# A change to a kernel

A Trainium2 kernel in Tile for eight cores. Each change is traced through the code before it is run; then its result is given, and at the end why.

## The inputs

From the reference program:

~~~python
kernel_name = 'mk_macaron_d1_jaxref_r8_e4ce5d'
~~~

The reference program's inputs, by name, type and shape, before any split over the cores:

~~~text
L0_attn_x: bfloat16 [2, 512, 256]
L0_attn_ln1_g: bfloat16 [256]
L0_attn_ln1_b: bfloat16 [256]
L0_attn_ln2_g: bfloat16 [256]
L0_attn_ln2_b: bfloat16 [256]
L0_attn_tm_decay: bfloat16 [256]
L0_attn_tm_first: bfloat16 [256]
L0_attn_tm_mk: bfloat16 [1, 1, 256]
L0_attn_tm_mv: bfloat16 [1, 1, 256]
L0_attn_tm_mr: bfloat16 [1, 1, 256]
L0_attn_Wk: bfloat16 [256, 256]
L0_attn_Wv: bfloat16 [256, 256]
L0_attn_Wr: bfloat16 [256, 256]
L0_attn_Wo: bfloat16 [256, 256]
L0_attn_cm_mk: bfloat16 [1, 1, 256]
L0_attn_cm_mr: bfloat16 [1, 1, 256]
L0_attn_Wkey: bfloat16 [1024, 256]
L0_attn_Wval: bfloat16 [256, 1024]
L0_attn_Wcr: bfloat16 [256, 256]
L0_ffn_router_w: bfloat16 [8, 256]
L0_ffn_shared_gate: bfloat16 [176, 256]
L0_ffn_shared_up: bfloat16 [176, 256]
L0_ffn_shared_down: bfloat16 [256, 176]
L0_ffn_w_gate: bfloat16 [8, 176, 256]
L0_ffn_w_up: bfloat16 [8, 176, 256]
L0_ffn_w_down: bfloat16 [8, 256, 176]
~~~

## The kernel

This version passes the check below.

~~~python
import concourse.bass as bass
from concourse import mybir
from concourse.libnrt import PhysicalAddress, get_dma_mask_from_physical, logical_to_physical_core_id
BF = mybir.dt.bfloat16
F32 = mybir.dt.float32
ALU = mybir.AluOpType
ACT = mybir.ActivationFunctionType
EPS = 1e-5
NT = 130
T1 = 129
LN_SET = "abs_reciprocal_sqrt_and_small"
EXP_SET = "exp_and_others"
def input_shard_spec():
    one = (("core_a", "core_b", "hbm"), None, None)
    return {"L0_ffn_w_down": one, "L0_ffn_w_up": one}
def kernel(tc, ins, outs):
    nc = tc.nc
    out = outs[0]
    with (
        tc.sbuf_pool(name="sb", bufs=1) as sb,
        tc.tile_pool(name="pT", bufs=3, space=bass.MemoryType.PSUM) as ppT,
        tc.tile_pool(name="pG", bufs=2, space=bass.MemoryType.PSUM) as ppG,
        tc.tile_pool(name="pU", bufs=2, space=bass.MemoryType.PSUM) as ppU,
        tc.tile_pool(name="pA", bufs=1, space=bass.MemoryType.PSUM) as ppA,
    ):
        _emit(tc, nc, ins, out, sb, ppT, ppG, ppU, ppA)
def _emit(tc, nc, ins, out, sb, ppT, ppG, ppU, ppA):
    every = [sb.tile(s, BF, name=f"every{i}")[:] for i, s in enumerate(([128, 4, 256], [64, 4, 256], [64, 4, 256]))]
    with tc.manual_schedule():
        _compute(tc, nc, ins, out, every, sb, ppT, ppG, ppU, ppA)
def _compute(tc, nc, ins, out, every, sb, ppT, ppG, ppU, ppA):
    V, S, P, PE, SP = nc.vector, nc.scalar, nc.gpsimd, nc.tensor, nc.sync
    x_rows = ins["L0_attn_x"].rearrange("b t h -> (b t) h")
    def T(shape, name, dt=F32):
        return sb.tile(shape, dt, name=name)
    idf = T([128, 128], "idf")
    idb = T([128, 128], "idb", BF)
    wg_n = T([128, 11, 256], "wg_n", BF)
    wu_n = T([88, 2, 256], "wu_n", BF)
    wuT = T([128, 8, 16, 11, 2], "wuT", BF)
    wd_n = T([128, 2, 176], "wd_n", BF)
    wdT = T([128, 11, 256], "wdT", BF)
    sg_n = T([88, 2, 256], "sg_n", BF)
    su_n = T([88, 2, 256], "su_n", BF)
    sd_n = T([128, 2, 176], "sd_n", BF)
    xn = T([128, 2, 256], "xn", BF)
    hm = T([128, 1], "hm")
    rw_n = T([8, 256], "rw_n", BF)
    wg_dr = ins["L0_ffn_w_gate"].rearrange("e i h -> (e i) h").rearrange("(p n) h -> p n h", n=11)
    pid = SP.partition_id()
    S.preload_act_table_set(LN_SET)
    V.memset(xn[:, 1, :], 0.0)
    P.memset(idf[:], 1.0)
    P.affine_select(out=idf[:], in_=idf[:], pattern=[[-1, 128]], compare_op=ALU.is_equal, fill=0.0, base=0, channel_multiplier=1)
    gather = tc.collective(replica_groups=[list(range(8))], shared_outs=[wuT[:], wdT[:], *every], sems=5)
    cc = gather.__enter__()
    P.dma_start(out=rw_n[:], in_=ins["L0_ffn_router_w"][:])
    P.dma_start(out=wg_n[:, 7:11], in_=wg_dr[:, 7:11])
    S.dma_start(out=wu_n[:], in_=ins["L0_ffn_w_up"].rearrange("o (k p) h -> p (o k) h", k=2))
    S.dma_start(out=wd_n[:], in_=ins["L0_ffn_w_down"].rearrange("e (p c) i -> p (e c) i", c=2))
    S.dma_start(out=wg_n[:, 0:3], in_=wg_dr[:, 0:3])
    SP.dma_start(out=xn[:, 0, :], in_=x_rows[bass.ds(pid * 128, 128), :])
    SP.dma_start(out=xn[0:2, 1, :], in_=x_rows[bass.ds((pid * 128 + 1022) % 1024, 2), :])
    SP.dma_start(out=wg_n[:, 3:7], in_=wg_dr[:, 3:7])
    PN = ["ln1_g", "ln1_b", "ln2_g", "ln2_b", "tm_mk", "tm_mv", "tm_mr", "cm_mk", "cm_mr"]
    NP = len(PN)
    pr = T([NP, 256], "pr", BF)
    for i, k in enumerate(PN):
        a = ins["L0_attn_" + k]
        SP.dma_start(out=pr[i : i + 1, :], in_=a.rearrange("a b h -> (a b) h") if len(a.shape) == 3 else a[:].unsqueeze(0))
    tfr = T([1, 256], "tfr", BF)
    SP.dma_start(out=tfr[:], in_=ins["L0_attn_tm_first"][:].unsqueeze(0))
    sq_n, sqT = {}, {}
    for k in ("Wk", "Wr", "Wv", "Wo", "Wcr"):
        sq_n[k] = T([128, 2, 256], "n_" + k, BF)
        sqT[k] = T([128, 2, 128, 2], k + "T", BF)
    key_n = T([128, 8, 256], "key_n", BF)
    val_n = T([128, 2, 1024], "val_n", BF)
    for k in ("Wk", "Wr", "Wv", "Wo"):
        SP.dma_start(out=sq_n[k][:], in_=ins["L0_attn_" + k].rearrange("(p c) h -> p c h", c=2))
    SP.dma_start(out=key_n[:], in_=ins["L0_attn_Wkey"].rearrange("(p n) h -> p n h", n=8))
    SP.dma_start(out=sq_n["Wcr"][:], in_=ins["L0_attn_Wcr"].rearrange("(p c) h -> p c h", c=2))
    SP.dma_start(out=val_n[:], in_=ins["L0_attn_Wval"].rearrange("(p c) i -> p c i", c=2))
    wz = T([128, 256], "wz", BF)
    V.memset(wz[:], 0.0)
    epsc = T([128, 2], "epsc")
    V.memset(epsc[:, 0:1], EPS)
    V.memset(epsc[:, 1:2], EPS * EPS)
    ones = T([128, 128], "ones", BF)
    V.memset(ones[:], 1.0 / 256)
    one_r = T([1, T1], "one_r", BF)
    V.memset(one_r[:], 1.0)
    V.tensor_copy(out=idb[:], in_=idf[:])
    hmt = T([128, 8], "hmt")
    V.memset(hmt[:], 1.0)
    V.memset(hmt[:, 0::4], 0.0)
    vpid = V.partition_id()
    V.tensor_copy(out=hm[:], in_=hmt[:, bass.ds(vpid, 1)])
    def keep_warm(k, pool=ppT, tag="T"):
        w = pool.tile([128, 256], F32, name="warm", tag=tag)
        for i in range(k):
            PE.matmul(w[:], lhsT=wz[:, 0:128], rhs=wz[:], start=True, stop=True)
    def evac(eng, dst, src, scale=None):
        if eng is V:
            if scale is None:
                V.tensor_copy(out=dst, in_=src)
            else:
                V.tensor_scalar(out=dst, in0=src, scalar1=scale, scalar2=None, op0=ALU.mult)
        else:
            S.activation(out=dst, in_=src, func=ACT.Copy, scale=1.0 if scale is None else scale)
    wgT = T([128, 11, 128, 2], "wgT", BF)
    wuo = T([128, 176, 2], "wuo", BF)
    sT = T([128, 4, 88, 2], "sT", BF)
    sdT = T([88, 2, 2, 128], "sdT", BF)
    wdo = T([128, 2, 2, 88], "wdo", BF)
    wds = T([88, 2, 256], "wds", BF)
    keyT = T([128, 8, 128, 2], "keyT", BF)
    valT = T([128, 4, 2, 128, 2], "valT", BF)
    def words(ap):
        return ap.bitcast(F32)
    def t_w(nats, dst, eng, rows=128, pool=ppT, tag="T"):
        ps = pool.tile([128, 4, 128], F32, name="psW", tag=tag)
        for i, nat in enumerate(nats):
            PE.transpose(out=ps[:, i, 0:rows], in_=nat, identity=idf[0:rows, 0:rows])
        return lambda: evac(eng, dst, ps[:, 0 : len(nats), 0:rows])
    def flat(a):
        return words(a.rearrange("p n q c -> p n (q c)"))
    def t_gu(nat, dst, n0, n1, eng):
        return t_w([words(nat[:, n, :]) for n in range(n0, n1)], flat(dst[:, n0:n1]), eng)
    def t_sh(eng):
        return t_w([words(nat[:, n, :]) for nat in (sg_n, su_n) for n in range(2)], flat(sT[:]), eng, 88)
    def t_down():
        for c in range(2):
            V.tensor_copy(out=wdo[:, c].rearrange("p k (j n) -> p k j n", n=11), in_=wd_n[:, c].rearrange("p (j k n) -> p k j n", k=2, n=11))
        ps = ppG.tile([88, 2, 256], BF, name="psD", tag="G")
        for k in range(2):
            for c in range(2):
                PE.transpose(out=ps[:, k, c * 128 : (c + 1) * 128], in_=wdo[:, c, k, :], identity=idb[:])
        return lambda: evac(S, wds[:], ps[:], scale=0.25)
    def t_up():
        ps = ppA.tile([128, 2, 88], F32, name="psU", tag="a0")
        for k in range(2):
            PE.transpose(out=ps[:, k, :], in_=words(wu_n[:, k, :]), identity=idf[0:88, 0:88])
        S.activation(out=words(wuo[:].rearrange("p i c -> p (i c)")), in_=ps[:].rearrange("p k i -> p (k i)"), func=ACT.Copy)
    def send_up():
        inc = cc.remote_dma_broadcast_einops(wuT[:].rearrange("p e j n c -> p e (j n c)"), wuo[:].rearrange("p i c -> p (i c)"), remote_sem=cc.sems[1], repeat="R p f -> S p R f")
        cc.wait_inc(cc.sems[1], inc, acquire=[wuT[:]])
    def send_down():
        inc = 0
        for k in range(2):
            inc += cc.remote_dma_broadcast_einops(wdT[k::2], wds[:, k, :], remote_sem=cc.sems[0], repeat="R (j n) f -> S (R j) n f", sizes={"n": 11})
        cc.wait_inc(cc.sems[0], inc, acquire=[wdT[:]])
    def t_sd(eng):
        ps = ppT.tile([128, 8, 128], BF, name="psT", tag="T")
        for n in range(2):
            for c in range(2):
                PE.transpose(out=ps[0:88, n * 2 + c, :], in_=sd_n[:, c, n::2], identity=idb[:])
        return lambda: evac(eng, sdT[:].rearrange("p n c q -> p (n c) q"), ps[0:88, 0:4, :], scale=0.25)
    def down_w(n):
        return wdT[:, n, :] if n < 11 else sdT[:, n - 11].rearrange("p c q -> p (c q)")
    def t_sq(k, eng):
        return t_w([words(sq_n[k][:, n, :]) for n in range(2)], flat(sqT[k][:]), eng)
    def t_key(h, eng):
        return t_w([words(key_n[:, n, :]) for n in range(h * 4, h * 4 + 4)], flat(keyT[:, h * 4 : h * 4 + 4]), eng)
    def t_val(h, eng):
        nats = [words(val_n[:, c, :])[:, m::4] for m in (2 * h, 2 * h + 1) for c in range(2)]
        return t_w(nats, flat(valT[:, 2 * h : 2 * h + 2].rearrange("p m c q e -> p (m c) q e")), eng)
    hid1 = T([128, 13, NT], "hid1", BF)
    hid2 = T([128, 13, 128], "hid2", BF)
    tnh = T([128, 13, NT], "tnh", BF)
    class Hidden:
        def __init__(self, n0, n1, z, t, hid):
            self.n0, self.n1, self.z, self.t, self.hid = n0, n1, z, t, hid
            self.p = 88 if n0 >= 11 else 128
        def w(self, up, n):
            if n >= 11:
                return sT[:, 2 * up + n - 11]
            if up:
                return wuT[:, :, :, n, :].rearrange("p e j c -> p (e j) c")
            return wgT[:, n]
        def mm(self, up):
            pool, tag = (ppU, "U") if up else (ppG, "G")
            ps = pool.tile([128, 512 // self.t, self.t], F32, name="up" if up else "gp", tag=tag)
            for n in range(self.n0, self.n1):
                for c in range(2):
                    PE.matmul(ps[0 : self.p, n - self.n0, :], lhsT=self.w(up, n)[:, :, c], rhs=self.z(c), start=(n == self.n0 and c == 0), stop=(n == self.n1 - 1 and c == 1), skip_group_check=True)
            return ps[0 : self.p, 0 : self.n1 - self.n0, :]
        def gate(self):
            self.g = self.mm(0)
        def up(self):
            self.u = self.mm(1)
        def tanh(self):
            self.th = tnh[0 : self.p, self.n0 : self.n1, 0 : self.t]
            S.activation(out=self.th, in_=self.g, func=ACT.Tanh, scale=0.5)
        def glu(self):
            self.hd = self.hid[0 : self.p, self.n0 : self.n1, :]
            V.scalar_tensor_tensor(out=self.hd, in0=self.th, scalar=1.0, in1=self.u, op0=ALU.add, op1=ALU.mult)
        def comb(self, cc, eng):
            eng.tensor_tensor(out=self.hd, in0=self.hd, in1=cc.unsqueeze(1).to_broadcast([128, self.n1 - self.n0, self.t]), op=ALU.mult)
    st = T([128, 2, 6], "st")
    mv = T([128, 2, 2], "mv")
    r0 = T([128, 2], "r0")
    m256 = T([128, 2], "m256")
    zt = T([128, 2, 256], "zt", BF)
    id2 = T([128, 128], "id2", BF)
    rwb = T([128, 8, 2], "rwb", BF)
    xT = T([128, NT, 2], "xT", BF)
    zb1 = T([128, NT, 2], "zb1", BF)
    GR = ((0, 128, slice(2, NT)), (1, 2, slice(0, 2)))
    def t_x(nat, name):
        ps = ppA.tile([128, NT], F32, name=name, tag="a0")
        for g, k, cols in GR:
            PE.transpose(out=ps[:, cols], in_=words(nat[0:k, g, :]), identity=idf[0:k, 0:k])
        return ps[:]
    def rsqrt(r, var):
        S.activation(out=r, in_=var, func=ACT.Abs_reciprocal_sqrt, bias=epsc[:, 0:1])
    keep_warm(11)
    t_up()
    send_up()
    P.dma_start(out=sg_n[:], in_=ins["L0_ffn_shared_gate"].rearrange("(p n) h -> p n h", n=2))
    P.dma_start(out=su_n[:], in_=ins["L0_ffn_shared_up"].rearrange("(p n) h -> p n h", n=2))
    e_d = t_down()
    P.dma_start(out=sd_n[:], in_=ins["L0_ffn_shared_down"].rearrange("(p c) i -> p c i", c=2))
    keep_warm(3)
    xps = t_x(xn, "xps")
    for g in (0, 1):
        V.bn_stats(out=st[:, g, :], in_=xn[:, g, :])
    for g in (0, 1):
        V.bn_aggr(out=mv[:, g, :], in_=st[:, g, :])
    rsqrt(r0[:], mv[:, :, 1])
    e_g0 = t_gu(wg_n, wgT, 0, 3, S)
    V.tensor_copy(out=words(xT[:].rearrange("p t c -> p (t c)")), in_=xps)
    V.tensor_scalar(out=m256[:], in0=mv[:, :, 0], scalar1=-256.0, scalar2=None, op0=ALU.mult)
    e_g0()
    e_d()
    S.preload_act_table_set(EXP_SET)
    rps = ppU.tile([128, 8], F32, name="rps", tag="U")
    PE.transpose(out=rps[:], in_=words(rw_n[:]), identity=idf[0:8, 0:8])
    e_g1 = t_gu(wg_n, wgT, 3, 7, V)
    keep_warm(1)
    for g in (0, 1):
        V.tensor_scalar(out=zt[:, g, :], in0=xn[:, g, :], scalar1=mv[:, g, 0:1], scalar2=r0[:, g : g + 1], op0=ALU.subtract, op1=ALU.mult)
    V.tensor_copy(out=words(rwb[:].rearrange("p e c -> p (e c)")), in_=rps[:])
    P.tensor_scalar(out=id2[:], in0=idb[:], scalar1=2.0, scalar2=None, op0=ALU.mult)
    send_down()
    zps = t_x(zt, "zps")
    e_g2 = t_gu(wg_n, wgT, 7, 11, S)
    V.tensor_copy(out=words(zb1[:].rearrange("p t c -> p (t c)")), in_=zps)
    e_g1()
    def bcast8(a, p, gs):
        return a.to_broadcast([p, gs, 8])
    H = [Hidden(n0, n1, lambda c: zb1[:, :, c], NT, hid1) for n0, n1 in ((0, 3), (3, 6), (6, 9), (9, 11), (11, 13))]
    lc = T([128, 2, 8], "lc")
    mx = T([128, 2, 8], "mx")
    ls = T([128, 2, 8], "ls")
    sl = T([128, 2, 8], "sl")
    ex = T([128, 2, 8], "ex")
    sm = T([128, 2], "sm")
    H[0].gate()
    H[0].tanh()
    e_g2()
    lg1 = ppU.tile([128, 3, 8], F32, name="lg1", tag="U")
    for c in range(2):
        PE.matmul(lg1[:, 2, :], lhsT=ones[:], rhs=rwb[:, :, c], start=(c == 0), stop=False, skip_group_check=True)
    for g in range(2):
        for c in range(2):
            PE.matmul(lg1[:, g, :], lhsT=xT[:, 2 - 2 * g : NT - 2 * g, c], rhs=rwb[:, :, c], start=False, stop=(g == 1 and c == 1), skip_group_check=True)
    for g in range(2):
        V.tensor_scalar(out=lc[:, g, :], in0=lg1[:, 2, :], scalar1=m256[:, g : g + 1], scalar2=None, op0=ALU.mult)
    V.tensor_tensor(out=lc[:], in0=lc[:], in1=lg1[:, 0:2, :], op=ALU.add)
    H[1].gate()
    H[1].tanh()
    for g in range(2):
        V.max(out=mx[:, g, :], in_=lc[:, g, :])
    H[0].up()
    V.tensor_tensor(out=ls[:], in0=lc[:], in1=bcast8(mx[:, :, 0:1], 128, 2), op=ALU.subtract)
    V.tensor_tensor(out=sl[:], in0=lc[:], in1=bcast8(mx[:, :, 1:2], 128, 2), op=ALU.is_ge)
    H[0].glu()
    H[1].up()
    for g in range(2):
        S.activation(out=ex[:, g, :], in_=ls[:, g, :], func=ACT.Exp, scale=r0[:, g : g + 1], accum_out=sm[:, g : g + 1])
    H[2].gate()
    H[2].tanh()
    H[1].glu()
    e_s = t_sh(S)
    e_s()
    V.reciprocal(out=sm[:], in_=sm[:])
    V.tensor_tensor(out=ex[:], in0=ex[:], in1=sl[:], op=ALU.mult)
    cb1 = T([128, 2, 8, 16], "cb1", BF)
    for g, k, cols in GR:
        V.tensor_scalar(out=cb1[0:k, g], in0=ex[0:k, g].unsqueeze(2).to_broadcast([k, 8, 16]), scalar1=sm[0:k, g : g + 1], scalar2=None, op0=ALU.mult)
    H[3].gate()
    H[3].tanh()
    H[2].up()
    hzT = T([128, 2, NT], "hzT")
    xzT = T([128, 2, NT], "xzT")
    P.tensor_scalar(out=hzT[:], in0=zb1[:].rearrange("p t c -> p c t"), scalar1=0.5, scalar2=None, op0=ALU.mult)
    P.tensor_tensor(out=xzT[:], in0=hzT[:], in1=xT[:].rearrange("p t c -> p c t"), op=ALU.add)
    d1 = [p.tile([128, NT], F32, name=f"d1{t}", tag=t)[:] for p, t in ((ppA, "a0"), (ppT, "T"))]
    c1p = ppT.tile([128, NT], F32, name="c1p", tag="T")
    for g, k, cols in GR:
        PE.matmul(c1p[:, cols], lhsT=cb1[0:k, g].rearrange("p e q -> p (e q)"), rhs=idb[0:k, 0:k], start=(g == 0), stop=(g == 1), skip_group_check=True)
    H[2].glu()
    c1 = T([128, NT], "c1", BF)
    V.tensor_copy(out=c1[:], in_=c1p[:])
    H[4].gate()
    H[4].tanh()
    H[0].comb(c1[:], P)
    H[3].up()
    e_sd = t_sd(S)
    e_sd()
    H[1].comb(c1[:], V)
    H[3].glu()
    H[4].up()
    H[2].comb(c1[:], V)
    H[3].comb(c1[:], V)
    H[4].glu()
    pps = ppT.tile([128, 16], F32, name="pps", tag="T")
    PE.transpose(out=pps[:, 0:NP], in_=words(pr[:]), identity=idf[0:NP, 0:NP])
    S.preload_act_table_set(LN_SET)
    pf = T([128, 2, NP], "pf")
    nb = T([128, 2, 2], "nb")
    hm1 = T([128, 1], "hm1")
    V.tensor_copy(out=pf[:], in_=pps[:, 0:NP].bitcast(BF).rearrange("p (n c) -> p c n", c=2))
    def spread(j, t, name):
        w = T([128, 2, t], name, BF)
        P.tensor_copy(out=w[:], in_=pf[:, :, j : j + 1].to_broadcast([128, 2, t]))
        return w
    P.tensor_scalar(out=hm1[:], in0=hm[:, 0:1], scalar1=-1.0, scalar2=None, op0=ALU.add)
    for i in range(2):
        P.tensor_scalar(out=nb[:, :, i], in0=pf[:, :, 1 + 2 * i], scalar1=hm1[:, 0:1], scalar2=None, op0=ALU.mult)
    b1t = spread(1, T1, "b1t")
    mkt = spread(4, T1, "mkt")
    mrt = spread(6, T1, "mrt")
    g1t = spread(0, NT, "g1t")
    P.tensor_scalar(out=g1t[:, :, 0:2], in0=g1t[:, :, 0:2], scalar1=hm[:, 0:1], scalar2=None, op0=ALU.mult)
    mvt = spread(5, T1, "mvt")
    def down1(ns, cs=(0, 1)):
        for n in ns:
            for c in cs:
                p = 88 if n >= 11 else 128
                PE.matmul(d1[c], lhsT=down_w(n)[:, c * 128 : (c + 1) * 128], rhs=hid1[0:p, n, :], start=n == 3, stop=n == 12)
    down1((3, 4, 5, 0, 1, 2))
    down1((6, 7, 8, 9, 10, 11, 12), (0,))
    down1((6, 7, 8, 9, 10, 11, 12), (1,))
    def bc2(r, t):
        return r.unsqueeze(1).to_broadcast([128, 2, t])
    def mean_mm(sp, src):
        for c in range(2):
            PE.matmul(sp, lhsT=ones[:], rhs=src[:, c, :], start=(c == 0), stop=(c == 1))
    def scale_shift(dg, r, i, t, k, name):
        h = T([128, 2, t], name, BF)
        for j in range(k):
            V.scalar_tensor_tensor(out=h[:, :, j : j + 1], in0=dg[:, :, j : j + 1], scalar=r[:, j : j + 1], in1=nb[:, :, i : i + 1], op0=ALU.mult, op1=ALU.add)
        V.tensor_tensor(out=h[:, :, k:t], in0=dg[:, :, k:t], in1=bc2(r[:, k:t], t - k), op=ALU.mult)
        dh = T([128, 2, t - 1], name + "d", BF)
        V.tensor_tensor(out=dh[:], in0=h[:, :, 1:t], in1=h[:, :, 0 : t - 1], op=ALU.subtract)
        return h, dh
    def mix(dh, m, t, name, eng=V):
        u = T([128, 2, t], name, BF)
        eng.tensor_tensor(out=u[:], in0=dh[:, :, 0:t], in1=m[:, :, 0:t], op=ALU.mult)
        return u
    def proj(ps, wT, n0, nb_, src, t, start=False, stop=False, hs=(0, 1)):
        for hc in hs:
            for j in range(nb_):
                PE.matmul(ps[:, j, :], lhsT=wT[:, n0 + j, :, hc], rhs=src[:, hc, 0:t], start=(start and j == 0 and hc == 0), stop=(stop and j == nb_ - 1 and hc == 1), skip_group_check=True)
    d1b = T([128, 2, NT], "d1b", BF)
    sq1 = T([128, 2, NT], "sq1", BF)
    for c in range(2):
        V.tensor_tensor(out=d1b[:, c], in0=d1[c], in1=xzT[:, c], op=ALU.add)
        V.tensor_tensor(out=sq1[:, c], in0=d1b[:, c], in1=d1b[:, c], op=ALU.mult)
    e_k = t_sq("Wk", S)
    e_r = t_sq("Wr", V)
    spm = ppG.tile([128, NT], F32, name="spm", tag="G")
    spq = ppU.tile([128, NT], F32, name="spq", tag="U")
    mean_mm(spm[:], d1b)
    e_k()
    e_r()
    m2 = T([128, NT], "m2")
    S.activation(out=m2[:], in_=spm[:], func=ACT.Square)
    mean_mm(spq[:], sq1)
    e_v = t_sq("Wv", S)
    e_o = t_sq("Wo", S)
    va = T([128, NT], "va")
    V.tensor_tensor(out=va[:], in0=spq[:], in1=m2[:], op=ALU.subtract)
    rc = T([128, NT], "rc", BF)
    ry = T([128, NT], "ry")
    S.activation(out=rc[:], in_=va[:], func=ACT.Abs_reciprocal_sqrt, scale=1.0 + EPS, bias=epsc[:, 1:2])
    rsqrt(ry[:], va[:])
    S.preload_act_table_set(EXP_SET)
    e_v()
    dc1 = T([128, 2, NT], "dc1", BF)
    dg1 = T([128, 2, NT], "dg1", BF)
    V.tensor_tensor(out=dc1[:], in0=d1b[:], in1=bc2(spm[:], NT), op=ALU.subtract)
    V.tensor_tensor(out=dg1[:], in0=dc1[:], in1=g1t[:], op=ALU.mult)
    kp = ppG.tile([128, 2, T1], F32, name="kp", tag="G")
    rp = ppU.tile([128, 2, T1], F32, name="rp", tag="U")
    vp = ppG.tile([128, 2, T1], F32, name="vp", tag="G")
    for j in range(2):
        PE.matmul(kp[:, j, :], lhsT=tfr[0:1, j::2], rhs=one_r[:], start=(j == 0), stop=False, skip_group_check=True)
    proj(kp, sqT["Wk"], 0, 2, b1t, T1)
    proj(rp, sqT["Wr"], 0, 2, b1t, T1, start=True)
    h1, dh1 = scale_shift(dg1, rc, 0, NT, 2, "h1")
    proj(vp, sqT["Wv"], 0, 2, b1t, T1, start=True)
    proj(kp, sqT["Wk"], 0, 2, h1, T1)
    proj(rp, sqT["Wr"], 0, 2, h1, T1)
    proj(vp, sqT["Wv"], 0, 2, h1, T1)
    uk = mix(dh1, mkt, T1, "uk")
    uv = mix(dh1, mvt, T1, "uv", P)
    ur = mix(dh1, mrt, T1, "ur")
    proj(kp, sqT["Wk"], 0, 2, uk, T1, stop=True)
    proj(rp, sqT["Wr"], 0, 2, ur, T1, stop=True)
    proj(vp, sqT["Wv"], 0, 2, uv, T1, stop=True)
    nm = T([128, 2, T1], "nm")
    V.tensor_scalar(out=nm[:], in0=kp[:], scalar1=1e38, scalar2=0.0, op0=ALU.add, op1=ALU.min)
    e2 = T([128, 2, T1], "e2", BF)
    e2r = T([128, 2, T1], "e2r", BF)
    ev = T([128, 2, T1], "ev", BF)
    tr = T([128, 2, T1], "tr")
    S.activation(out=tr[:], in_=rp[:], func=ACT.Tanh, scale=0.5)
    S.activation(out=e2[:], in_=nm[:], func=ACT.Exp)
    S.activation(out=e2r[:], in_=nm[:], func=ACT.Exp, scale=-1.0)
    e_o()
    e_key0 = t_key(0, S)
    e_key0()
    S.preload_act_table_set(LN_SET)
    y = T([128, 2, T1], "y", BF)
    P.tensor_tensor(out=y[:], in0=dc1[:, :, 1:NT], in1=bc2(ry[:, 1:NT], T1), op=ALU.mult)
    b2t = spread(3, T1, "b2t")
    mxt = spread(7, 128, "mxt")
    g2t = spread(2, T1, "g2t")
    P.tensor_scalar(out=g2t[:, :, 0:1], in0=g2t[:, :, 0:1], scalar1=hm[:, 0:1], scalar2=None, op0=ALU.mult)
    mct = spread(8, 128, "mct")
    qv = T([128, 2, T1], "qv", BF)
    V.scalar_tensor_tensor(out=qv[:], in0=tr[:], scalar=1.0, in1=vp[:], op0=ALU.add, op1=ALU.mult)
    V.tensor_tensor(out=ev[:], in0=e2[:], in1=e2r[:], op=ALU.mult)
    s1 = T([128, 2, T1], "s1", BF)
    V.tensor_tensor(out=s1[:], in0=qv[:], in1=ev[:], op=ALU.mult)
    e_key1 = t_key(1, V)
    e_key1()
    d2 = ppU.tile([128, 2, T1], F32, name="d2", tag="U")
    for c in range(2):
        PE.matmul(d2[:, c, :], lhsT=id2[:], rhs=y[:, c, :], start=(c == 0), stop=False, skip_group_check=True)
    e_cr = t_sq("Wcr", V)
    for c in range(2):
        for ci in range(2):
            PE.matmul(d2[:, c, :], lhsT=sqT["Wo"][:, c, :, ci], rhs=s1[:, ci, :], start=False, stop=(c == 1 and ci == 1), skip_group_check=True)
    d2b = T([128, 2, T1], "d2b", BF)
    sq2 = T([128, 2, T1], "sq2", BF)
    V.tensor_scalar(out=d2b[:], in0=d2[:], scalar1=0.5, scalar2=None, op0=ALU.mult)
    V.tensor_tensor(out=sq2[:], in0=d2b[:], in1=d2b[:], op=ALU.mult)
    spm2 = ppG.tile([128, T1], F32, name="spm2", tag="G")
    spq2 = ppU.tile([128, T1], F32, name="spq2", tag="U")
    e_val0 = t_val(0, V)
    KG = ((0, 2), (2, 5), (5, 8))
    kkp = [p.tile([128, 4, 128], F32, name="kkp", tag=t) for p, t in ((ppG, "G"), (ppT, "T"), (ppG, "G"))]
    proj(kkp[0], keyT, 0, KG[0][1], b2t, 128, start=True, hs=(0,))
    mean_mm(spm2[:], d2b)
    proj(kkp[0], keyT, 0, KG[0][1], b2t, 128, hs=(1,))
    m22 = T([128, T1], "m22")
    S.activation(out=m22[:], in_=spm2[:], func=ACT.Square)
    mean_mm(spq2[:], sq2)
    e_cr()
    va2 = T([128, T1], "va2")
    r2 = T([128, T1], "r2", BF)
    V.tensor_tensor(out=va2[:], in0=spq2[:], in1=m22[:], op=ALU.subtract)
    rsqrt(r2[:], va2[:])
    S.preload_act_table_set(EXP_SET)
    dc2 = T([128, 2, T1], "dc2", BF)
    dg2 = T([128, 2, T1], "dg2", BF)
    V.tensor_tensor(out=dc2[:], in0=d2b[:], in1=bc2(spm2[:], T1), op=ALU.subtract)
    V.tensor_tensor(out=dg2[:], in0=dc2[:], in1=g2t[:], op=ALU.mult)
    rs = ppA.tile([128, 256], F32, name="rs", tag="a0")
    for c in range(2):
        for i, (b, o) in enumerate(((d1b, 2), (d2b, 1))):
            PE.matmul(rs[:, c * 128 : (c + 1) * 128], lhsT=b[:, c, o : o + 128], rhs=idb[:], start=(c == 0 and i == 0), stop=(c == 1 and i == 1), skip_group_check=True)
    crp = ppU.tile([128, 256], F32, name="crp", tag="U")
    def proj_cr(src, start=False, stop=False):
        for hc in range(2):
            PE.matmul(crp[:], lhsT=src[:, hc, 0:128], rhs=sqT["Wcr"][:, :, :, hc].rearrange("p n q -> p (n q)"), start=(start and hc == 0), stop=(stop and hc == 1))
    proj(kkp[1], keyT, 2, 3, b2t, 128, start=True)
    proj_cr(b2t, start=True)
    e_val1 = t_val(1, S)
    proj(kkp[2], keyT, 5, 3, b2t, 128, start=True)
    h2, dh2 = scale_shift(dg2, r2, 1, T1, 1, "h2")
    ukk = mix(dh2, mxt, 128, "ukk")
    xkk = T([128, 2, 128], "xkk", BF)
    V.tensor_tensor(out=xkk[:], in0=h2[:, :, 0:128], in1=ukk[:], op=ALU.add)
    ucr = mix(dh2, mct, 128, "ucr", P)
    e_val0()
    e_val1()
    kk = T([128, 8, 128], "kk", BF)
    tk = T([128, 8, 128], "tk", BF)
    proj(kkp[0], keyT, 0, 2, h2, 128)
    proj_cr(h2)
    proj(kkp[0], keyT, 0, 2, ukk, 128, stop=True)
    proj(kkp[1], keyT, 2, 3, xkk, 128, stop=True)
    proj(kkp[2], keyT, 5, 3, xkk, 128, stop=True)
    proj_cr(ucr, stop=True)
    for (n0, n1), ps in zip(KG, kkp):
        S.activation(out=tk[:, n0:n1], in_=ps[:, 0 : n1 - n0], func=ACT.Tanh, scale=0.5)
    tcr = T([128, 256], "tcr")
    S.activation(out=tcr[:], in_=crp[:], func=ACT.Tanh, scale=0.5)
    S.preload_act_table_set(LN_SET)
    kvp = [p.tile([128, 128], F32, name="kvp" + t, tag=t)[:] for p, t in ((ppU, "U"), (ppT, "T"))]
    def val(c, ns):
        for n in ns:
            PE.matmul(kvp[c], lhsT=kk[:, n, :], rhs=valT[:, n // 2, c, :, n % 2], start=(n == 0), stop=(n == 7))
    for (n0, n1), ps in zip(KG, kkp):
        V.scalar_tensor_tensor(out=kk[:, n0:n1], in0=tk[:, n0:n1], scalar=1.0, in1=ps[:, 0 : n1 - n0], op0=ALU.add, op1=ALU.mult)
    for ns in ((0, 1), (2, 3, 4), (5, 6, 7)):
        for c in range(2):
            val(c, ns)
    skv = T([128, 256], "skv")
    x3 = T([128, 256], "x3")
    st3 = T([128, 2, 6], "st3")
    mv3 = T([128, 2], "mv3")
    hs = [slice(0, 128), slice(128, 256)]
    for i, q in enumerate(hs):
        V.scalar_tensor_tensor(out=skv[:, q], in0=tcr[:, q], scalar=1.0, in1=kvp[i], op0=ALU.add, op1=ALU.mult)
    for q in hs:
        V.scalar_tensor_tensor(out=x3[:, q], in0=skv[:, q], scalar=0.25, in1=rs[:, q], op0=ALU.mult, op1=ALU.add)
    for i, q in enumerate(hs):
        V.bn_stats(out=st3[:, i, :], in_=x3[:, q])
    keep_warm(16)
    V.bn_aggr(out=mv3[:], in_=st3[:].rearrange("p a b -> p (a b)"))
    r3 = T([128, 1], "r3")
    rsqrt(r3[:], mv3[:, 1:2])
    S.preload_act_table_set(EXP_SET)
    xc = T([128, 256], "xc", BF)
    V.tensor_scalar(out=xc[:], in0=x3[:], scalar1=mv3[:, 0:1], scalar2=None, op0=ALU.subtract)
    dr = T([128, 128], "dr", BF)
    V.tensor_scalar(out=dr[:], in0=idb[:], scalar1=r3[:, 0:1], scalar2=None, op0=ALU.mult)
    zp3 = ppT.tile([128, 2, 128], F32, name="zp3", tag="T")
    for c in range(2):
        PE.matmul(zp3[:, c, :], lhsT=xc[:, c * 128 : (c + 1) * 128], rhs=dr[:], start=(c == 0), stop=(c == 1), skip_group_check=True)
    z3T = T([128, 2, 128], "z3T", BF)
    V.tensor_copy(out=z3T[:], in_=zp3[:])
    hz = T([128, 256], "hz")
    xz = T([128, 256], "xz")
    P.tensor_scalar(out=hz[:], in0=xc[:], scalar1=r3[:, 0:1], scalar2=0.5, op0=ALU.mult, op1=ALU.mult)
    P.tensor_tensor(out=xz[:], in0=hz[:], in1=x3[:], op=ALU.add)
    H = [Hidden(n0, n1, lambda c: z3T[:, c, :], 128, hid2) for n0, n1 in ((0, 4), (4, 8), (8, 11), (11, 13))]
    op = [p.tile([128, 128], F32, name="op" + t, tag=t)[:] for p, t in ((ppA, "a0"), (ppT, "T"))]
    def down2(ns, cs=(0, 1)):
        for n in ns:
            p = 88 if n >= 11 else 128
            for c in cs:
                PE.matmul(op[c], lhsT=hid2[0:p, n, :], rhs=down_w(n)[:, c * 128 : (c + 1) * 128], start=(n == 4), stop=(n == 12))
    lg2 = ppT.tile([128, 8], F32, name="lg2", tag="T")
    for c in range(2):
        PE.matmul(lg2[:], lhsT=z3T[:, c, :], rhs=rwb[:, :, c], start=(c == 0), stop=(c == 1))
    H[0].gate()
    H[0].up()
    mx2 = T([128, 8], "mx2")
    nb2 = T([128, 1], "nb2")
    sl2 = T([128, 8], "sl2")
    ex2 = T([128, 8], "ex2")
    sm2 = T([128, 1], "sm2")
    V.max(out=mx2[:], in_=lg2[:])
    V.tensor_scalar(out=nb2[:], in0=mx2[:, 0:1], scalar1=-1.0, scalar2=None, op0=ALU.mult)
    V.tensor_scalar(out=sl2[:], in0=lg2[:], scalar1=mx2[:, 1:2], scalar2=None, op0=ALU.is_ge)
    S.activation(out=ex2[:], in_=lg2[:], func=ACT.Exp, bias=nb2[:, 0:1], accum_out=sm2[:, 0:1])
    H[0].tanh()
    V.reciprocal(out=sm2[:], in_=sm2[:])
    V.scalar_tensor_tensor(out=ex2[:], in0=ex2[:], scalar=sm2[:, 0:1], in1=sl2[:], op0=ALU.mult, op1=ALU.mult)
    cb2 = T([128, 8, 16], "cb2", BF)
    V.tensor_copy(out=cb2[:], in_=ex2[:].unsqueeze(2).to_broadcast([128, 8, 16]))
    H[1].gate()
    H[0].glu()
    c2p = ppT.tile([128, 128], F32, name="c2p", tag="T")
    c2 = T([128, 128], "c2", BF)
    H[1].tanh()
    H[1].up()
    PE.matmul(c2p[:], lhsT=cb2[:].rearrange("p e q -> p (e q)"), rhs=idb[:], start=True, stop=True)
    S.copy(out=c2[:], in_=c2p[:])
    H[2].gate()
    H[1].glu()
    H[2].tanh()
    H[0].comb(c2[:], P)
    H[2].up()
    H[3].gate()
    H[3].tanh()
    H[1].comb(c2[:], V)
    H[2].glu()
    H[3].up()
    H[2].comb(c2[:], V)
    H[3].glu()
    down2((4, 5, 6, 7))
    down2((0, 1, 2, 3))
    down2((8, 9, 10))
    for c in range(2):
        down2((11, 12), (c,))
    mine = T([128, 256], "mine", BF)
    for c in range(2):
        V.tensor_tensor(out=mine[:, c::2], in0=op[c], in1=xz[:, c * 128 : (c + 1) * 128], op=ALU.add)
    for arm in tc.SwitchCoreId([mybir.EngineType.Pool, mybir.EngineType.SP, mybir.EngineType.Activation]):
        rank = arm.logical % 8
        node = arm.node_id_4
        chip = [logical_to_physical_core_id(arm.logical - rank + r, node, trn_type="TRN2") for r in range(8)]
        masks = [get_dma_mask_from_physical(core, chip[0]) for core in chip]
        to = PhysicalAddress.from_phys(chip[0], node_id=node)
        near = rank < 4
        for k in (0,) if near else (1, 2):
            rows = mine[:] if near else mine[64 * (k - 1) : 64 * k]
            cc.remote_dma(every[k][:, rank % 4, :], rows, remote_sem=cc.sems[2 + k], pid=to.pnc, routing_id=to.rid, dma_engine_mask=masks[rank])
        if rank == 0:
            for k, senders in enumerate((masks[0:4], masks[4:8], masks[4:8])):
                cc.wait_inc(cc.sems[2 + k], sum(bin(m).count("1") for m in senders), acquire=[every[k]])
            rows = out.rearrange("b t h -> (b t) h").rearrange("(r p) h -> p r h", p=128)
            SP.dma_start(out=rows[:, 0:4], in_=every[0])
            S.dma_start(out=rows[0:64, 4:8], in_=every[1])
            SP.dma_start(out=rows[64:128, 4:8], in_=every[2])
    gather.__exit__(None, None, None)
~~~

## The check

Each version is built for the chip and then run in the instruction-level simulator with its race detector on. The run must end, and the outputs must be finite and agree with the reference within bounds. A version can fail by a data race, a semaphore race, a deadlock, NaN or inf, wrong values, a read of memory that it has not written, or a refusal by the build. The simulator fills memory that was never written with NaN and refuses most reads of bytes that still belong to an earlier tile. Tile gives a tile its slot at its first write; tiles of one tag take their slots in the order in which the code first writes them, while other ready work may be reordered; a deadlock over slots is found when the kernel is built. The race detector takes semaphore waits and drains, with what follows from them, as order. Queue order serves between TensorE's matmuls and transposes, except in the row-tile case below; on another engine it does not order a compute instruction's write after an earlier compute instruction's read, whatever the distance. It also counts as data races, when nothing orders them, two engines on one PSUM bank and 32-partition quadrant, reads included; two matmuls from different row tiles of one tiling mode into one bank and quadrant; and two Pool instructions in which different Q7 cores both read or both write the same 16 partitions, the cores being counted from each operand's start partition. A wait on an engine's compute instruction covers its earlier compute instructions. Most reads of SBUF or PSUM bytes last written under another tensor's name are refused, padding included.

## Change 1, to the kernel above

~~~diff
--- before.py
+++ after.py
@@ -136,7 +136,7 @@
         for k in range(2):
             for c in range(2):
                 PE.transpose(out=ps[:, k, c * 128 : (c + 1) * 128], in_=wdo[:, c, k, :], identity=idb[:])
-        return lambda: evac(S, wds[:], ps[:], scale=0.25)
+        return lambda: evac(V, wds[:], ps[:], scale=0.25)
     def t_up():
         ps = ppA.tile([128, 2, 88], F32, name="psU", tag="a0")
         for k in range(2):
@@ -232,21 +232,22 @@
     V.tensor_copy(out=words(xT[:].rearrange("p t c -> p (t c)")), in_=xps)
     V.tensor_scalar(out=m256[:], in0=mv[:, :, 0], scalar1=-256.0, scalar2=None, op0=ALU.mult)
     e_g0()
-    e_d()
     S.preload_act_table_set(EXP_SET)
     rps = ppU.tile([128, 8], F32, name="rps", tag="U")
     PE.transpose(out=rps[:], in_=words(rw_n[:]), identity=idf[0:8, 0:8])
-    e_g1 = t_gu(wg_n, wgT, 3, 7, V)
-    keep_warm(1)
+    e_g1 = t_gu(wg_n, wgT, 3, 5, V)
     for g in (0, 1):
         V.tensor_scalar(out=zt[:, g, :], in0=xn[:, g, :], scalar1=mv[:, g, 0:1], scalar2=r0[:, g : g + 1], op0=ALU.subtract, op1=ALU.mult)
     V.tensor_copy(out=words(rwb[:].rearrange("p e c -> p (e c)")), in_=rps[:])
     P.tensor_scalar(out=id2[:], in0=idb[:], scalar1=2.0, scalar2=None, op0=ALU.mult)
+    zps = t_x(zt, "zps")
+    e_g3 = t_gu(wg_n, wgT, 5, 7, V)
+    e_d()
     send_down()
-    zps = t_x(zt, "zps")
     e_g2 = t_gu(wg_n, wgT, 7, 11, S)
     V.tensor_copy(out=words(zb1[:].rearrange("p t c -> p (t c)")), in_=zps)
     e_g1()
+    e_g3()
     def bcast8(a, p, gs):
         return a.to_broadcast([p, gs, 8])
     H = [Hidden(n0, n1, lambda c: zb1[:, :, c], NT, hid1) for n0, n1 in ((0, 3), (3, 6), (6, 9), (9, 11), (11, 13))]
@@ -386,9 +387,9 @@
     rc = T([128, NT], "rc", BF)
     ry = T([128, NT], "ry")
     S.activation(out=rc[:], in_=va[:], func=ACT.Abs_reciprocal_sqrt, scale=1.0 + EPS, bias=epsc[:, 1:2])
+    e_v()
     rsqrt(ry[:], va[:])
     S.preload_act_table_set(EXP_SET)
-    e_v()
     dc1 = T([128, 2, NT], "dc1", BF)
     dg1 = T([128, 2, NT], "dg1", BF)
     V.tensor_tensor(out=dc1[:], in0=d1b[:], in1=bc2(spm[:], NT), op=ALU.subtract)
~~~

### Trace

1. Hunks in order.
 - `t_down`: the evacuation of `psD` (tag "G") into `wds` moves from `S` to `V`.
 - Middle hunk: early `e_d()` and `keep_warm(1)` go. `e_g1` shrinks from 3..7 to 3..5, and a new `e_g3` covers 5..7 (tag "T"). `zps` (tag "a0") is transposed before `send_down`. `e_d()` now sits just before `send_down()`, and `e_g3()` follows `e_g1()`.
 - Last hunk: `e_v()` moves ahead of `rsqrt(ry[:], va[:])` on `S`.

2. Is the moved evacuation legal on the Vector engine? `evac` with `eng is V` and a scale runs `V.tensor_scalar(out=dst, in0=src, scalar1=scale, scalar2=None, op0=ALU.mult)`. Both sides are [88, 2, 256] bf16, from PSUM to SBUF. The Trainium skill's PSUM page lets VectorE read PSUM in any dtype at element alignment; its 4-byte rule concerns writes, and this write goes to SBUF. There is one tensor input and an immediate, and both operands start at partition 0. The product by 0.25 is what the Scalar copy computed.

3. Is all of `psD` written before it is read? The transposes have k in 0..1 and c in 0..1, each filling `ps[:, k, c*128:(c+1)*128]`: columns 0..255 of both rows, 88 partitions, 1024 bytes per partition. Every run is even and starts on a 4-byte boundary. Coverage is full.

4. Does the later release of `psD` block tag "G"? There are two slots: `psD` takes the first, `H[0].gate()` the second, and `H[1].gate()` the first again, after `e_d` on `V`. `e_d` precedes every `Hidden` call in program order and waits only for transposes issued in `t_down`. No cycle forms.

5. Tag "T", three slots (0, 1, 2). Before: warm, warm, g0, g1, warm, g2. Now: `keep_warm(11)` 0, `keep_warm(3)` 1, g0 2, g1 0, g3 1, g2 2. The count is the same.
 - g1, g3 and g2 are live together, exactly three.
 - g2 needs g0 released, and `e_g0()` stands earlier on `S`.
 - The next tile, `t_sh`, takes slot 0 after `e_g1()`, also earlier. By then `e_g3()` and `e_g2()` are in the code too.
 Allocation closes.

6. Do the split pieces cover `wgT`? g0 writes 0..2, g1 3..4, g3 5..6, g2 7..10. `H[1].gate()` reads n = 3, 4, 5, so it needs both g1 and g3; both evacuations are coded before it, and Tile tracks those writes. For g1, `ps[:, 0 : len(nats), 0:rows]` is [128, 2, 128] against `flat(dst[:, 3:5])`, also [128, 2, 128]. Each `t_w` call has its own `ps`, so the closures do not mix. Sources `wg_n[:, 3:7]` come from the SP DMA.

7. Can the engines wait in a circle in the middle hunk?
 - PE: rps, g1, zps (waits for `zt`), g3, g2, then gate 0.
 - V: `zt` (waits for `r0` from `S`), `rwb` (rps), `e_d` (psD), `zb1` (zps), g1, g3.
 - S: r0, g0, table preload, then tanh 0 and g2.
 zps takes the single "a0" slot after `xT` was copied from `xps`, earlier on `V`. No `V` item needs a PE item placed behind a wait on later `V` work. Acyclic.

8. Is `send_down` still ordered after `wds`? `e_d()` is written immediately before it, so the remote copies read `wds` after a tracked `V` write, under the same name. The queue that issues the broadcast is inside the collective and not printed. Whether Pool, SP or `S` waits there, `e_d` depends only on earlier work: `r0` and `rw_n` were issued above. `wait_inc` still sums both k, and `wdT` is first read in `down1`, far later. The other cores run the same order, so no core needs a peer's later data to send. The semaphore amounts are unchanged.

9. Dropping `keep_warm(1)`: its matmul wrote only a scratch tile nobody read. No wait is lost with a consumer.

10. Last hunk: `e_v` runs `ACT.Copy` between two `Abs_reciprocal_sqrt` calls while `LN_SET` is active. Could Copy miss the table? The Trainium skill's activation page says cheap functions such as copy appear in every set. `e_v` writes `sqT["Wv"]`, first read in `proj(vp, ...)` later, and its transposes precede it on PE without needing `ry`. `ry` is still written before `y` reads it. The EXP preload still follows both root calls.

11. PSUM banks: the pools hold 3 + 2 + 2 + 1 = 8 banks, one tile each, so `V` reading `psD` while PE writes zps or g3 touches different banks. No SBUF tile is added.

12. Weighing: no fault was found. The riskiest new access is the `V` read of `psD` into `wds` feeding the remote broadcast; `e_d()` directly above `send_down()` closes it, with "G" reuse following in `H[1].gate()`. The remaining doubt lies in the unprinted collective. The forecast is a pass.

Verdict before the run: it passes the check (chance of passing: 94 in 100).

### Result

The version passed the check.

## Why change 1 passed

A near version read memory that it had not written, or went out of bounds:

~~~text
concourse.bass_interp.WorkerFailure: Worker process crashed during simulation: 2 (exit code 1), 4 (exit code 1), 5 (exit code 1)
Worker 2 raised RuntimeError: Attempt to read data for sbuf tensor wds_196 (id: 46) accessed memory that's uninitialized
(The other workers' errors are in this exception's `raised`, and on stderr.)
~~~

From that version to this one:

~~~diff
--- before.py
+++ after.py
@@ -241,8 +241,8 @@
     V.tensor_copy(out=words(rwb[:].rearrange("p e c -> p (e c)")), in_=rps[:])
     P.tensor_scalar(out=id2[:], in0=idb[:], scalar1=2.0, scalar2=None, op0=ALU.mult)
-    send_down()
     zps = t_x(zt, "zps")
     e_g3 = t_gu(wg_n, wgT, 5, 7, V)
     e_d()
+    send_down()
     e_g2 = t_gu(wg_n, wgT, 7, 11, S)
     V.tensor_copy(out=words(zb1[:].rearrange("p t c -> p (t c)")), in_=zps)
~~~

The riskiest place is `wds`. `t_down` issues the copies into `wdo` and the transposes, and returns a lambda; `wds` gets its bytes when that lambda runs, at `e_d()`. `send_down` then pushes `wds[:, k, :]` to every core.

The change drops the early `e_d()` and puts the call immediately above `send_down()`. Tile tracks dependencies from the accesses traced so far, so the Vector write is recorded first and the broadcast waits for it.

The near version had `send_down()` above `zps = t_x(zt, "zps")`, with `e_d()` still below `e_g3`. No write of `wds` had been traced when the send was, so nothing held the send back. Worker 2 stopped on "Attempt to read data for sbuf tensor wds_196", uninitialized; only that one line moves between the two versions. The rule comes from the code and the message: in straight code such as this, a tracked read does not wait for a write coded after it.

`cc.wait_inc(cc.sems[0], inc, acquire=[wdT[:]])` could not have helped, since it guards later accesses of `wdT` on the receiving core, not the source `wds`.

The split also holds: g1 and g3 fill `wgT` 3..4 and 5..6 before `H[1].gate()` reads 3, 4 and 5.

The trace in hindsight. The forecast was right. Step 8 decided it, by finding `e_d()` directly above `send_down()` and the write of `wds` under the same name; step 12 named that as the riskiest access. Recounted: six tag "T" tiles on both sides, 1024 bytes per partition of `psD`, eight PSUM banks. Step 8 left the queue that issues the broadcast open, as it is not printed; the pass settles that doubt for the simulator only. The behaviour on a chip is not run.

To carry over. When an evacuation is deferred in a returned closure and its call is moved, check that the call still stands in the code before the first read of its destination, a remote send's source included. A wait on the send's destination does not make the send wait for the write of its source.
